# A change to a kernel

A Trainium2 kernel in Tile. Each change is traced through the code before it is run; then its result is given, and at the end why.

## The kernel

This version passes the check below.

~~~python
from contextlib import ExitStack
import concourse.bass as bass
import concourse.tile as tile
from concourse import mybir
from concourse.masks import make_identity
from concourse._compat import with_exitstack
F32 = mybir.dt.float32
F32R = mybir.dt.float32r
BF16 = mybir.dt.bfloat16
I32 = mybir.dt.int32
AF = mybir.ActivationFunctionType
ALU = mybir.AluOpType
AX = mybir.AxisListType
P = 128
LN_EPS = 1e-5
RMS_EPS = 1e-6
KQ_EPS = 1e-6
TOPK = 4
PAD = -3.3e38
TAKEN = -3.0e38
MASK = -1e6
PAR = dict(
    bg=1, fs=2, bs=2, pg=7, pe=5, sv=2, xg=2, hid=2, y=2, xT=2, nf=30.0, nb=24.0, lag_b=2.0, lf=2.0, lb=1.5, parts=(10, 6),
    lag_e=(0.1, 0.1), le=(5.0, 4.0), lag_c=(0.1, 0.1), lc=(4.0, 2.0),
    prep0=0.28, prep=0.06, prep1=0.0, x2_pool=0, lo_pool=(0, 1), h_pool=0, qk4=2, a1=1, half=3, h2=2, yk=2, x=3,
    trickle=6, owed=16, idx=4, sq_act=1,
    va=3, h=3, qk=2, sq=2, hT=2, zT=2, qT=2, kT=2, qd=2, exp_sb=0, pe_bias=8, yn=2, st=2, m1=3, m2=4,
)
def bucket_ranges(n_buckets, max_distance, longest):
    exact = n_buckets // 2
    ratio = max_distance // exact
    los = list(range(exact))
    for b in range(exact, n_buckets):
        d = exact
        while d**exact < ratio ** (b - exact) * exact**exact:
            d += 1
        los.append(d)
    his = los[1:] + [longest]
    return [(lo, min(hi, longest)) for lo, hi in zip(los, his)]
@with_exitstack
def adaln_block(
    ctx: ExitStack,
    tc: tile.TileContext,
    x: bass.AP,
    ln1_w: bass.AP,
    Wq: bass.AP,
    Wk: bass.AP,
    Wv: bass.AP,
    rel_bias: bass.AP,
    scale: bass.AP,
    Wo: bass.AP,
    ln2_w: bass.AP,
    W1: bass.AP,
    W2: bass.AP,
    gate_w: bass.AP,
    w1: bass.AP,
    w3: bass.AP,
    w2: bass.AP,
    e_bias: bass.AP,
    c: bass.AP,
    wmod: bass.AP,
    out: bass.AP,
):
    nc = tc.nc
    B, S, E = x.shape
    H = scale.shape[0]
    D = E // H
    NB = rel_bias.shape[0]
    HID = W1.shape[1]
    NH = HID // P
    NE, _, I = w1.shape
    BG = PAR["bg"]
    sizes = [BG] * (B // BG)
    NG = len(sizes)
    first = [sum(sizes[:g]) for g in range(NG)]
    parts = PAR["parts"]
    NP = len(parts)
    WE = 2 * I + E
    TS = S // P
    MT = BG * TS
    HG = 4
    NHG = H // HG
    VW = 32
    GL = 3 * P - 1
    xf = x.rearrange("b s e -> (b s) e")
    of = out.rearrange("b s e -> (b s) e")
    const = ctx.enter_context(tc.tile_pool(name="const", bufs=1))
    dram = ctx.enter_context(tc.tile_pool(name="dram", bufs=1, space=bass.MemoryType.DRAM))
    dram2 = ctx.enter_context(tc.tile_pool(name="dram2", bufs=2, space=bass.MemoryType.DRAM))
    io = ctx.enter_context(tc.tile_pool(name="io", bufs=1))
    wk = ctx.enter_context(tc.tile_pool(name="wk", bufs=1))
    st = ctx.enter_context(tc.tile_pool(name="st", bufs=PAR["st"]))
    pp = ctx.enter_context(tc.tile_pool(name="pp", bufs=2))
    ps_v = ctx.enter_context(tc.tile_pool(name="ps_v", bufs=1, space=bass.MemoryType.PSUM))
    ps_g = ctx.enter_context(tc.tile_pool(name="ps_g", bufs=PAR["pg"], space=bass.MemoryType.PSUM))
    def misc():
        return ps_g.tile([P, 512], F32, tag="pg", name="misc")
    kept = ctx.enter_context(tc.tile_pool(name="kept", bufs=1))
    setup = ctx.enter_context(ExitStack())
    once = setup.enter_context(tc.tile_pool(name="once", bufs=1))
    def load(out, in_):
        tc.keep_in_program_order(nc.sync.dma_start(out=out, in_=in_))
    def rows(g):
        return slice(first[g] * S, (first[g] + sizes[g]) * S)
    def load_x(g):
        t = io.tile([P, sizes[g] * TS, E], F32, tag="x", name="x_sb", bufs=PAR["x"])
        load(out=t, in_=xf[rows(g), :].rearrange("(i p) e -> p i e", p=P))
        return t
    c_sb = once.tile([B, E], F32, name="c_sb")
    load(out=c_sb, in_=c)
    wmod_sb = once.tile([P, 6 * E], F32, name="wmod_sb")
    load(out=wmod_sb, in_=wmod)
    xs = {0: load_x(0)}
    ln1_col = const.tile([P, 1], F32, name="ln1_col")
    load(out=ln1_col, in_=ln1_w.rearrange("(e o) -> e o", o=1))
    wqkv = once.tile([P, 3, E], F32, name="wqkv")
    for n, w in enumerate((Wq, Wk, Wv)):
        nc.sync.dma_start(out=wqkv[:, n, :], in_=w)
    rb_sb = once.tile([NB, H], F32, name="rb_sb")
    load(out=rb_sb, in_=rel_bias)
    scale_col = once.tile([H, 1], F32, name="scale_col")
    load(out=scale_col, in_=scale.rearrange("(h o) -> h o", o=1))
    scale_bc = const.tile([P, H], F32, name="scale_bc")
    load(out=scale_bc, in_=scale.partition_broadcast(P))
    ident = const.tile([P, P], F32, name="ident")
    make_identity(nc, ident)
    def split_parts(name, src, pool=const):
        hi, lo = (pool.tile(list(src.shape), F32R, name=f"{name}_{part}") for part in ("hi", "lo"))
        tc.keep_in_program_order(nc.scalar.copy(hi, src))
        tc.keep_in_program_order(nc.vector.tensor_tensor(lo, src, hi.bitcast(F32), ALU.subtract))
        return hi, lo
    def product(out, lhs, rhs):
        (lh, ll), (rh, rl) = lhs, rhs
        nc.tensor.matmul(out, ll, rh, start=True, stop=False)
        nc.tensor.matmul(out, lh, rl, start=False, stop=False)
        nc.tensor.matmul(out, lh, rh, start=False, stop=True)
    def filled(shape, value, name, pool=const):
        t = pool.tile(shape, F32, name=name)
        nc.vector.memset(t, value)
        return t
    eps_kq = filled([P, 1], KQ_EPS, "eps_kq")
    ones_col = filled([P, 1], 1.0, "ones_col")
    minus_half = filled([P, MT], -0.5, "minus_half")
    vas = [filled([P, MT, H * (D + 1) + VW - D - 1], 1.0, f"va_{n}") for n in range(PAR["va"])]
    qk4s = []
    for n in range(PAR["qk4"]):
        t = const.tile([P, 2, H, 4, D], F32R, name=f"qk4_{n}")
        nc.vector.memset(t.bitcast(F32), 0.0)
        qk4s.append(t)
    qds = []
    for n in range(PAR["qd"]):
        t = const.tile([P, NHG, HG, P], F32R, name=f"qd_{n}")
        nc.vector.memset(t.bitcast(F32), 0.0)
        qds.append(t)
    ident_r = const.tile([P, P], F32R, name="ident_r")
    nc.vector.tensor_copy(ident_r, ident)
    sc = once.tile([B, E], F32, name="sc")
    nc.scalar.activation(sc, c_sb, AF.Tanh, scale=0.5)
    nc.vector.scalar_tensor_tensor(sc, sc, 1.0, c_sb, ALU.add, ALU.mult)
    nc.vector.tensor_scalar(sc, sc, 0.5, None, ALU.mult)
    pt = misc()
    nc.tensor.transpose(pt[:, :B], sc, ident[:B, :B])
    scT = once.tile([P, B], F32, name="scT")
    nc.vector.tensor_copy(scT, pt[:, :B])
    def clamp_gain(dst, src):
        sign = once.tile(list(src.shape), F32, tag="sign", name="sign")
        nc.vector.tensor_scalar(sign, src, 0.0, 2.0, ALU.is_ge, ALU.mult)
        size = once.tile(list(src.shape), F32, tag="size", name="size")
        nc.vector.tensor_scalar(size, src, -1.0, None, ALU.mult)
        nc.vector.tensor_tensor(size, size, src, ALU.max)
        nc.vector.tensor_scalar(size, size, 0.25, None, ALU.max)
        nc.vector.scalar_tensor_tensor(dst, sign, -1.0, size, ALU.add, ALU.mult)
    halves = [slice(0, 3 * E), slice(3 * E, 6 * E)]
    mods = {}
    def mod_tiles(g):
        return (
            wk.tile([P, sizes[g], 2, E], F32, tag="mod_1", name="mod_1", bufs=PAR["m1"]),
            wk.tile([P, sizes[g], 3, E], F32, tag="mod_2", name="mod_2", bufs=PAR["m2"]),
        )
    mods[0] = mod_tiles(0)
    def rows_of(n, shift, scale, gain, src):
        nc.vector.tensor_copy(shift, src[:, :E])
        nc.vector.tensor_scalar(scale, src[:, E : 2 * E], 1.0, None, ALU.add)
        if gain is not None:
            clamp_gain(gain, src[:, 2 * E : 3 * E])
    for n in range(2):
        for b in range(sizes[0]):
            pt = misc()
            nc.tensor.matmul(
                pt[:, : 3 * E], scT[:, b : b + 1].to_broadcast([P, P]), wmod_sb[:, halves[n]], start=True, stop=True
            )
            m1, m2 = (m[:, b] for m in mods[0])
            rows_of(n, *([m2[:, 1, :], m2[:, 2, :], None] if n else [m1[:, 0, :], m1[:, 1, :], m2[:, 0, :]]), pt)
    mod_a = once.tile([B, 6, E], F32, name="mod_a")
    for n in range(2):
        pt = misc()
        nc.tensor.matmul(pt[:B, : 3 * E], scT, wmod_sb[:, halves[n]], start=True, stop=True)
        rows_of(n, *(mod_a[:, 3 * n + k, :] for k in range(3)), pt[:B])
    mod_d = dram.tile([1, B * 6 * E], F32, name="mod_d")
    load(out=mod_d.rearrange("o (b e) -> (o b) e", b=B), in_=mod_a.rearrange("b k e -> b (k e)"))
    def load_rows(dst, g, k0, k1):
        src = mod_d[:, :]
        load(
            out=dst,
            in_=bass.AP(
                src.tensor, src.offset + (first[g] * 6 + k0) * E, [[0, P], [6 * E, sizes[g]], [1, (k1 - k0) * E]]
            ),
        )
    def load_mod(g):
        mods[g] = mod_tiles(g)
        for m, k0, k1 in zip(mods[g], (0, 2), (2, 5)):
            load_rows(m.rearrange("p b k e -> p b (k e)"), g, k0, k1)
    load_mod(1)
    wqkv_r = split_parts("wqkv", wqkv.rearrange("p n e -> p (n e)"))
    w1a_r = []
    rbT = once.tile([H, NB], F32, name="rbT")
    pt = misc()
    nc.tensor.transpose(pt[:H, :NB], rb_sb, ident[:NB, :NB])
    nc.vector.tensor_scalar(rbT, pt[:H, :NB], scale_col, None, ALU.mult)
    by_dist = once.tile([H, GL], F32, name="by_dist")
    nc.vector.memset(by_dist[:, S - 1 :], 0.0)
    nc.vector.tensor_scalar(by_dist[:, S - 1 :], by_dist[:, S - 1 :], scale_col, MASK, ALU.mult, ALU.add)
    ranges = bucket_ranges(NB, 128, S)
    single = [b for b, (lo, hi) in enumerate(ranges) if hi == lo + 1 == b + 1][-1]
    nc.vector.tensor_copy(by_dist[:, S - 1 - single : S - 1], rbT[:, single:0:-1])
    for b, (lo, hi) in enumerate(ranges):
        if b > single and hi > lo:
            nc.vector.tensor_copy(by_dist[:, S - hi : S - lo], rbT[:, b : b + 1].to_broadcast([H, hi - lo]))
    wall = const.tile([P, NE, WE], F32, name="wall")
    wallf = wall.rearrange("p e w -> p (e w)")
    dist_d = dram.tile([H, GL], F32, name="dist_d")
    load(out=dist_d, in_=by_dist)
    near = PAR["pe_bias"] < 2 * NHG
    eb = [const.tile([P, H, P], F32, name=f"eb_{n}") if n or near else None for n in range(TS)]
    bias_hi, bias_lo = (const.tile([P, H, P], F32R, name=f"bias_{part}") for part in ("hi", "lo"))
    src = dist_d[:, :]
    revs = []
    for n in range(TS):
        rev = wallf[:, n * H * P : (n + 1) * H * P].rearrange("p (h q) -> p h q", q=P)
        load(
            out=rev, in_=bass.AP(src.tensor, src.offset + (TS - 1 - n) * P, [[1, P], [GL, H], [1, P]])
        )
        revs.append(rev)
    xs[1] = load_x(1)
    wo_sb = const.tile([P, E], F32, name="wo_sb")
    load(out=wo_sb, in_=Wo)
    ln2_col = const.tile([P, 1], F32, name="ln2_col")
    load(out=ln2_col, in_=ln2_w.rearrange("(e o) -> e o", o=1))
    w1a_sb = once.tile([P, HID], F32, name="w1a_sb")
    load(out=w1a_sb, in_=W1)
    w2a_sb = const.tile([P, NH, E], F32, name="w2a_sb")
    load(out=w2a_sb, in_=W2.rearrange("(n p) e -> p n e", p=P))
    gate_sb = once.tile([NE, E], F32, name="gate_sb")
    load(out=gate_sb, in_=gate_w)
    ebias_bc = const.tile([P, NE], F32, name="ebias_bc")
    load(out=ebias_bc, in_=e_bias.partition_broadcast(P))
    gateT = const.tile([P, NE], F32, name="gateT")
    groups, g0 = [], 0
    for n in parts:
        groups.append(list(range(g0, g0 + n // BG)))
        g0 += n // BG
    part_of = {g: p for p in range(NP) for g in groups[p]}
    tokens = [n * S for n in parts]
    quads = [(TOPK * t // P + NE - 1 + 3) // 4 for t in tokens]
    assert 4 * max(quads) <= P
    MAXT = max(tokens) // P
    xs_rows = [NE * (P + t) for t in tokens]
    xs_d = [dram.tile([xs_rows[p], E], F32, name=f"xs_{p}") for p in range(NP)]
    ys_d = [dram.tile([4 * quads[p] * P, E], F32, name=f"ys_{p}") for p in range(NP)]
    x2_d = [dram.tile([sizes[g] * S, E], F32, name=f"x2_{g}") for g in range(NG)]
    writers = [[] for _ in range(NP)]
    late = []
    def counted(shape, pattern, base, step, name):
        t = const.tile(shape, F32, name=name)
        nc.gpsimd.iota(t, pattern, base=base, channel_multiplier=step, allow_small_or_imprecise_dtypes=True)
        return t
    zeros = filled([P, E], 0.0, "zeros", once)
    for p in range(NP):
        dst = xs_d[p][:, :]
        ins = nc.scalar.dma_start(
            out=bass.AP(dst.tensor, dst.offset, [[E, P], [(P + tokens[p]) * E, NE], [1, E]]),
            in_=zeros[:, None, :].to_broadcast([P, NE, E]),
        ).ins
        tc.add_to_no_dep_group(f"rows_{p}", ins)
        writers[p].append(ins)
    ends = [counted([P, NE], [[P + t, NE]], P, 0, f"end_{p}") for p, t in enumerate(tokens)]
    base_cols = [counted([NE, 1], [[0, 1]], P, P + t, f"base_{p}") for p, t in enumerate(tokens)]
    steps = counted([P, MAXT], [[P, MAXT]], 0, 0, "steps")
    steps_col = const.tile([P, 2], F32, name="steps_col")
    for n, by in enumerate((1, P)):
        nc.gpsimd.iota(
            steps_col[:, n : n + 1], [[0, 1]], base=0, channel_multiplier=by, allow_small_or_imprecise_dtypes=True
        )
    expert_at = counted([P, NE], [[WE, NE]], 0, 0, "expert_at")
    order = once.tile([P, P], F32, name="order")
    nc.gpsimd.iota(order, [[1, P]], base=0, channel_multiplier=-1, allow_small_or_imprecise_dtypes=True)
    before = const.tile([P, P], BF16, name="before")
    nc.vector.tensor_scalar(before, order, 0.0, None, ALU.is_gt)
    upto = const.tile([NE, 2 * NE], F32, name="upto")
    for n, op in enumerate((ALU.is_ge, ALU.is_gt)):
        nc.vector.tensor_scalar(upto[:, n * NE : (n + 1) * NE], order[:NE, :NE], 0.0, None, op)
    ones_b = const.tile([P, P], BF16, name="ones_b")
    nc.vector.memset(ones_b, 1.0)
    prepared = []
    def prepare():
        for n in range(TS):
            rev = revs[n][:, :, ::-1]
            if eb[n] is not None:
                nc.scalar.activation(eb[n], rev, AF.Exp)
            if n == 0:
                nc.scalar.copy(bias_hi, rev)
                nc.vector.tensor_tensor(bias_lo, rev, bias_hi.bitcast(F32), ALU.subtract)
            yield
        for n, w in enumerate((w1, w3)):
            load(out=wall[:, :, n * I : (n + 1) * I], in_=w.rearrange("e h i -> h e i"))
        load(out=wall[:I, :, 2 * I :], in_=w2.rearrange("e i h -> i e h"))
        pt = misc()
        nc.tensor.transpose(pt[:, :NE], gate_sb, ident[:NE, :NE])
        nc.vector.tensor_copy(gateT, pt[:, :NE])
        w1a_r.extend(split_parts("w1a", w1a_sb))
        yield
        setup.close()
        prepared.append(True)
    def rsqrt(src, eps, name):
        shape = list(src.shape)
        r = st.tile(shape, F32, tag=f"r_{name}", name=f"r_{name}")
        nc.vector.tensor_scalar(r, src, eps, None, ALU.add)
        nc.gpsimd.tensor_tensor(r, r, minus_half[:, : shape[1]], ALU.pow)
        return r
    def ln_stats(src, name):
        NT = src.shape[1]
        s6 = st.tile([P, NT, 6], F32, tag=f"s6_{name}", name=f"s6_{name}")
        mv = st.tile([P, NT, 2], F32, tag=f"mv_{name}", name=f"mv_{name}")
        for i in range(NT):
            nc.vector.bn_stats(s6[:, i, :], src[:, i, :])
            nc.vector.bn_aggr(mv[:, i, :], s6[:, i, :])
        return mv, rsqrt(mv[:, :, 1], LN_EPS, name)
    def mean_square_r(src, name):
        NT = src.shape[1]
        ss = st.tile([P, NT], F32, tag=f"ss_{name}", name=f"ss_{name}")
        for i in range(NT):
            sq = st.tile([P, E], F32, tag="sq_junk", name="sq_junk")
            nc.scalar.activation(sq, src[:, i, :], AF.Square, scale=E**-0.5, accum_out=ss[:, i : i + 1])
        return rsqrt(ss, RMS_EPS, name)
    def transposed(src):
        pt = misc()
        for i in range(src.shape[1]):
            nc.tensor.transpose(pt[:, i * P : (i + 1) * P], src[:, i, :], ident)
        return pt
    def scaled_parts(src, scale, name):
        hi, lo = (wk.tile(list(src.shape), F32R, tag=f"{name}_{part}", name=f"{name}_{part}", bufs=PAR[name]) for part in ("hi", "lo"))
        nc.scalar.activation(hi, src, AF.Copy, scale=scale)
        nc.vector.scalar_tensor_tensor(lo, src, scale, hi.bitcast(F32), ALU.mult, ALU.subtract)
        return hi, lo
    fronts, routed, done = {}, {}, {}
    def front(g):
        x_sb = xs.pop(g)
        va = vas[g % PAR["va"]]
        vh = va[:, :, : H * (D + 1)].rearrange("p i (h v) -> p i h v", v=D + 1)
        mod, mod2 = mods.pop(g)
        NT = sizes[g] * TS
        T = NT * P
        if g + 2 < NG:
            load_mod(g + 2)
            xs[g + 2] = load_x(g + 2)
        mv, rstd = ln_stats(x_sb, "ln1")
        yield 1
        h = wk.tile([P, NT, E], F32, tag="h", name="h", bufs=PAR["h"])
        for i in range(NT):
            b = i // TS
            (nc.gpsimd if PAR["h_pool"] else nc.vector).scalar_tensor_tensor(
                h[:, i, :], x_sb[:, i, :], mv[:, i, 0:1], mod[:, b, 1, :], ALU.subtract, ALU.mult
            )
            nc.vector.scalar_tensor_tensor(
                h[:, i, :], h[:, i, :], rstd[:, i : i + 1], mod[:, b, 0, :], ALU.mult, ALU.add
            )
        yield 1
        r1 = mean_square_r(h, "rms1")
        pt = transposed(h)
        hT = scaled_parts(pt[:, :T], ln1_col, "hT")
        yield 1
        qk = wk.tile([P, NT, 2 * H, D], F32, tag="qk", name="qk", bufs=PAR["qk"])
        ss = st.tile([P, NT, 2 * H], F32, tag="ss_kq", name="ss_kq")
        for i in range(NT):
            pt = misc()
            product(pt[:, : 3 * E], [t[:, i * P : (i + 1) * P] for t in hT], wqkv_r)
            nc.scalar.activation(
                qk[:, i].rearrange("p h d -> p (h d)"), pt[:, : 2 * E], AF.Copy, scale=r1[:, i : i + 1]
            )
            v_in = pt[:, 2 * E : 3 * E].rearrange("p (h d) -> p h d", d=D)
            nc.scalar.activation(vh[:, i, :, :D], v_in, AF.Copy, scale=r1[:, i : i + 1])
            sq = wk.tile([P, 2 * H, D], F32, tag="sq", name="sq", bufs=PAR["sq"])
            if PAR["sq_act"]:
                nc.scalar.activation(
                    sq.rearrange("p h d -> p (h d)"), pt[:, : 2 * E], AF.Square, scale=r1[:, i : i + 1]
                )
            else:
                nc.gpsimd.tensor_tensor(sq, qk[:, i], qk[:, i], ALU.mult)
            yield 1
            nc.vector.tensor_reduce(ss[:, i], sq, AX.X, ALU.add)
        qkf = qk.rearrange("p i h d -> p (i h) d")
        yield 1
        rkq = st.tile([P, NT, 2 * H], F32, tag="rkq", name="rkq")
        nc.scalar.activation(rkq, ss, AF.Sqrt, bias=eps_kq)
        yield 1
        nc.vector.reciprocal(rkq, rkq)
        nc.vector.tensor_tensor(
            rkq[:, :, :H], rkq[:, :, :H], scale_bc[:, None, :].to_broadcast([P, NT, H]), ALU.mult
        )
        nc.vector.tensor_tensor(
            qkf, qkf, rkq.rearrange("p i h -> p (i h)")[:, :, None].to_broadcast([P, NT * 2 * H, D]), ALU.mult
        )
        yield 1
        qds_, kTs = {}, {}
        def split(i):
            qk4 = qk4s[i % PAR["qk4"]]
            src = qk[:, i].rearrange("p (n h) d -> p n h d", n=2)
            nc.scalar.copy(qk4[:, 0, :, 0:2, :], src[:, 0, :, None, :].to_broadcast([P, H, 2, D]))
            nc.scalar.copy(qk4[:, 1, :, 0:3:2, :], src[:, 1, :, None, :].to_broadcast([P, H, 2, D]))
            for n, at in ((0, 2), (1, 1)):
                (nc.gpsimd if n in PAR["lo_pool"] else nc.vector).tensor_tensor(
                    qk4[:, n, :, at, :], src[:, n], qk4[:, n, :, 0, :].bitcast(F32), ALU.subtract
                )
        def turn(i, n):
            name = ("qT", "kT")[n]
            turned = wk.tile([P, NHG, P], F32R, tag=name, name=name, bufs=PAR[name])
            pt = misc()
            for hg in range(NHG):
                nc.tensor.matmul(
                    pt[:, hg * P : (hg + 1) * P],
                    qk4s[i % PAR["qk4"]][:, n, hg * HG : (hg + 1) * HG].rearrange("p h c d -> p (h c d)"), ident_r,
                    start=True, stop=True,
                )
            nc.scalar.copy(turned, pt.rearrange("p (g t) -> p g t", t=P))
            if n:
                kTs[i] = turned
            else:
                qds_[i] = qds[(g * TS + i) % PAR["qd"]]
                for r in range(HG):
                    rows = slice(r * 4 * D, (r + 1) * 4 * D)
                    nc.sync.dma_start(out=qds_[i][rows, :, r, :].bitcast(F32), in_=turned[rows].bitcast(F32))
        yn = wk.tile([P, NT, H, D], F32, tag="yn", name="yn", bufs=PAR["yn"])
        def weights(b, hg, kt, qt):
            ps = misc()
            pe = pp.tile([P, HG, P], F32, tag="pe", name="pe", bufs=PAR["pe"])
            pef = pe.rearrange("p r q -> p (r q)")
            heads = slice(hg * HG, (hg + 1) * HG)
            on_pe = kt == qt and 2 * hg + kt < PAR["pe_bias"]
            if on_pe:
                for part in (bias_hi, bias_lo):
                    nc.tensor.matmul(
                        ps, ident_r, part[:, heads].rearrange("p h q -> p (h q)"), start=part is bias_hi, stop=False
                    )
            nc.tensor.matmul(
                ps, kTs[b * TS + kt][:, hg], qds_[b * TS + qt][:, hg].rearrange("p r q -> p (r q)"),
                start=not on_pe, stop=True,
            )
            if on_pe:
                nc.scalar.activation(pef, ps, AF.Exp)
            else:
                bias = eb[qt - kt][:, heads].rearrange("p r q -> p (r q)")
                mid = pef if PAR["exp_sb"] else ps
                nc.scalar.activation(mid, ps, AF.Exp)
                nc.vector.tensor_tensor(pef, mid, bias, ALU.mult)
            return pe
        def values(b, hg, pv, pes):
            for (kt, qt), pe in pes.items():
                for r in range(HG):
                    c0 = (hg * HG + r) * (D + 1)
                    nc.tensor.matmul(
                        pv[r * VW : (r + 1) * VW, hg % 2, qt * P : (qt + 1) * P],
                        va[:, b * TS + kt, c0 : c0 + VW], pe[:, r, :],
                        start=kt == 0, stop=kt == qt,
                    )
        def divided(b, hg, sv):
            pt = misc()
            ptv = pt.rearrange("p (i h v) -> p i h v", i=TS, v=VW)
            for i in range(TS):
                for n in range(2):
                    nc.tensor.transpose(
                        pt[:, (2 * i + n) * P : (2 * i + n + 1) * P], sv[:, n, i * P : (i + 1) * P], ident
                    )
            rs = st.tile([P, TS, 2 * HG], F32, tag="rs", name="rs")
            nc.vector.tensor_scalar(rs, ptv[:, :, :, D], 1e-36, None, ALU.max)
            nc.vector.reciprocal(rs, rs)
            h0 = (hg - 1) * HG
            nc.vector.tensor_tensor(
                yn[:, b * TS : (b + 1) * TS, h0 : h0 + 2 * HG, :], ptv[:, :, :, :D],
                rs[:, :, :, None].to_broadcast([P, TS, 2 * HG, D]), ALU.mult,
            )
        for i in range(TS):
            split(i)
            yield 1
            turn(i, 0)
            yield 0.5
            turn(i, 1)
            yield 0.5
        ahead = [(split, (i,)) if n < 0 else (turn, (i, n)) for i in range(TS, NT) for n in (-1, 0, 1)]
        todo = []
        for b in range(sizes[g]):
            for hg in range(NHG):
                pes = {}
                for kt, qt in ((0, 0), (0, 1), (1, 1)):
                    pes[kt, qt] = weights(b, hg, kt, qt)
                    yield 0.7
                    if ahead:
                        f, a = ahead.pop(0)
                        f(*a)
                        yield 0.7
                    if todo:
                        f, a = todo.pop(0)
                        f(*a)
                        yield 0.7
                if hg % 2 == 0:
                    pv = ps_v.tile([P, 2, S], F32, tag="pv", name="pv")
                todo.append((values, (b, hg, pv, pes)))
                if hg % 2:
                    def saved(b, hg, pv):
                        sv = pp.tile([P, 2, S], F32, tag="sv", name="sv", bufs=PAR["sv"])
                        nc.scalar.copy(sv, pv)
                        todo.append((divided, (b, hg, sv)))
                    todo.append((saved, (b, hg, pv)))
        while todo:
            f, a = todo.pop(0)
            f(*a)
            yield 0.7
        pt = misc()
        for kt in range(TS):
            for b in range(sizes[g]):
                nc.tensor.matmul(
                    pt[b * VW : b * VW + 1, :E], ones_col, vh[:, b * TS + kt, :, :D], start=(kt == 0), stop=(kt == TS - 1)
                )
        for b in range(sizes[g]):
            nc.vector.tensor_scalar_mul(
                yn[:1, b * TS].rearrange("p h d -> p (h d)"), pt[b * VW : b * VW + 1, :E], 1.0 / S
            )
        fronts[g] = x_sb, mod2, h, yn
        yield 1
    def temp(name, shape):
        return wk.tile(shape, F32, tag="half", name=name, bufs=PAR["half"])
    def back(g):
        x_sb, mod, h, yn = fronts.pop(g)
        NT = sizes[g] * TS
        T = NT * P
        pt = transposed(yn.rearrange("p i h d -> p i (h d)"))
        yT = temp("yT", [P, T])
        nc.scalar.copy(yT, pt[:, :T])
        yield 1
        pt = misc()
        for i in range(NT):
            nc.tensor.matmul(pt[:, i * E : (i + 1) * E], yT[:, i * P : (i + 1) * P], wo_sb, start=True, stop=True)
        y = temp("y", [P, NT, E])
        nc.vector.tensor_tensor(
            y.rearrange("p i e -> p (i e)"), pt[:, :T], h.rearrange("p i e -> p (i e)"), ALU.add
        )
        yield 1
        pt = transposed(y)
        zT = scaled_parts(pt[:, :T], ln2_col, "zT")
        r2 = mean_square_r(y, "rms2")
        yield 1
        x2 = temp("x2", [P, NT, E])
        for b in range(sizes[g]):
            a1 = wk.tile([P, NH, S], F32, tag="a1", name="a1", bufs=PAR["a1"])
            for n in range(0, NH, 2):
                pt = misc()
                for k in range(2):
                    product(
                        pt[:, k * S : (k + 1) * S], [t[:, (n + k) * P : (n + k + 1) * P] for t in w1a_r],
                        [t[:, b * S : (b + 1) * S] for t in zT],
                    )
                nc.scalar.activation(a1[:, n : n + 2, :].rearrange("p n t -> p (n t)"), pt, AF.Relu)
                yield 1
            pt = misc()
            for i in range(TS):
                for n in range(NH):
                    nc.tensor.matmul(
                        pt[:, i * E : (i + 1) * E], a1[:, n, i * P : (i + 1) * P], w2a_sb[:, n, :],
                        start=(n == 0), stop=(n == NH - 1),
                    )
            part = x2[:, b * TS : (b + 1) * TS, :]
            for i in range(TS):
                t = b * TS + i
                nc.vector.scalar_tensor_tensor(
                    x2[:, t, :], pt[:, i * E : (i + 1) * E], r2[:, t : t + 1], y[:, t, :], ALU.mult, ALU.add
                )
            (nc.gpsimd if PAR["x2_pool"] else nc.vector).tensor_tensor(part, part, mod[:, b, 0:1, :].to_broadcast([P, TS, E]), ALU.mult)
            yield 1
        (nc.gpsimd if PAR["x2_pool"] else nc.vector).tensor_tensor(x_sb, x2, x_sb, ALU.add)
        x2 = x_sb
        nc.sync.dma_start(out=x2_d[g].rearrange("(i p) e -> p i e", p=P), in_=x2)
        mv, rstd = ln_stats(x2, "ln2")
        yield 1
        h2 = wk.tile([P, NT, E], F32, tag="h2", name="h2", bufs=PAR["h2"])
        for i in range(NT):
            b = i // TS
            nc.vector.scalar_tensor_tensor(
                h2[:, i, :], x2[:, i, :], mv[:, i, 0:1], mod[:, b, 2, :], ALU.subtract, ALU.mult
            )
            nc.vector.scalar_tensor_tensor(
                h2[:, i, :], h2[:, i, :], rstd[:, i : i + 1], mod[:, b, 1, :], ALU.mult, ALU.add
            )
            yield 0.5
        pt = transposed(h2)
        h2T = temp("h2T", [P, T])
        nc.scalar.copy(h2T, pt[:, :T])
        yield 1
        pt = misc()
        for i in range(NT):
            nc.tensor.matmul(pt[:, i * NE : (i + 1) * NE], h2T[:, i * P : (i + 1) * P], gateT, start=True, stop=True)
        s = st.tile([P, NT, NE], F32, tag="s", name="s")
        sf = s.rearrange("p i e -> p (i e)")
        nc.scalar.activation(sf, pt[:, : NT * NE], AF.Exp, scale=-1.0)
        nc.vector.tensor_scalar(sf, sf, 1.0, None, ALU.add)
        nc.vector.reciprocal(sf, sf)
        v = st.tile([P, NT, NE + 4], F32, tag="v", name="v")
        nc.gpsimd.memset(v[:, :, NE:], PAD)
        nc.vector.tensor_tensor(v[:, :, :NE], s, ebias_bc[:, None, :].to_broadcast([P, NT, NE]), ALU.add)
        yield 1
        top = st.tile([P, NT, 8], F32, tag="top", name="top")
        for i in range(NT):
            nc.vector.max(top[:, i, :], v[:, i, :])
        nc.vector.memset(top[:, :, TOPK:], PAD)
        vr = st.tile([P, NT, NE + 4], F32, tag="vr", name="vr")
        for i in range(NT):
            nc.vector.match_replace(vr[:, i, :], top[:, i, :], v[:, i, :], TAKEN)
        yield 1
        p = part_of[g]
        sel = st.tile([P, NT, NE], BF16, tag="sel", name="sel")
        nc.vector.tensor_tensor(sel, v[:, :, :NE], vr[:, :, :NE], ALU.not_equal)
        pt = misc()
        nc.tensor.matmul(pt[:, : NT * NE], before, sel.rearrange("p i e -> p (i e)"), start=True, stop=False)
        for i in range(1, NT):
            nc.tensor.matmul(
                pt[:, i * NE : NT * NE], ones_b, sel[:, i - 1 : i, :].to_broadcast([P, NT - i, NE]),
                start=False, stop=(i == NT - 1),
            )
        for i in range(NT):
            nc.tensor.matmul(pt[:, NT * NE : (NT + 1) * NE], ones_b, sel[:, i, :], start=(i == 0), stop=(i == NT - 1))
        slot = kept.tile([P, NT, NE], F32, name=f"slot_{g}")
        nc.vector.tensor_tensor(
            slot, pt[:, : NT * NE].rearrange("p (i e) -> p i e", e=NE),
            ends[p][:, None, :].to_broadcast([P, NT, NE]), ALU.add,
        )
        nc.vector.tensor_tensor(ends[p], ends[p], pt[:, NT * NE : (NT + 1) * NE], ALU.add)
        nc.vector.tensor_tensor(slot, slot, sel, ALU.mult)
        yield 1
        tops, idx = places(slot, NT, f"slots_{g}")
        for i in range(NT):
            for k in range(TOPK):
                rows_out.append((p, h2[:, i, :], idx[:, i, k : k + 1]))
        hit = wk.tile([P, NT, TOPK, NE], F32, tag="hit", name="hit")
        nc.vector.tensor_tensor(
            hit, slot[:, :, None, :].to_broadcast([P, NT, TOPK, NE]),
            tops[:, :, :TOPK, None].to_broadcast([P, NT, TOPK, NE]), ALU.is_equal,
        )
        nc.vector.tensor_tensor(hit, hit, s[:, :, None, :].to_broadcast([P, NT, TOPK, NE]), ALU.mult)
        w = kept.tile([P, NT, TOPK], F32, name=f"weights_{g}")
        nc.vector.tensor_reduce(w, hit, AX.X, ALU.add)
        yield 1
        tot = st.tile([P, NT], F32, tag="tot", name="tot")
        nc.vector.tensor_reduce(tot, w, AX.X, ALU.add)
        nc.vector.reciprocal(tot, tot)
        nc.vector.tensor_scalar(tot, tot, 0.5, None, ALU.mult)
        nc.vector.tensor_tensor(w, w, tot[:, :, None].to_broadcast([P, NT, TOPK]), ALU.mult)
        routed[g] = slot, w
        yield 1
    rows_out = []
    def scatter():
        p, row, at = rows_out.pop(0)
        ins = nc.gpsimd.indirect_dma_start(
            out=xs_d[p][:, :], out_offset=bass.IndirectOffsetOnAxis(ap=at, axis=0), in_=row, in_offset=None
        ).ins
        tc.declare_no_dep(ins, group=f"rows_{p}", reason="each token has a row of its own with each expert")
        tc.add_to_no_dep_group(f"rows_{p}", ins)
        writers[p].append(ins)
    def places(src, NT, name):
        tops = st.tile([P, NT, 8], F32, tag="tops", name="tops")
        for i in range(NT):
            nc.vector.max(tops[:, i, :], src[:, i, :])
        idx = st.tile([P, NT, TOPK], I32, tag="idx", name=name, bufs=PAR["idx"])
        nc.vector.tensor_copy(idx, tops[:, :, :TOPK])
        return tops, idx
    def tables(p):
        end = ends[p]
        pt = misc()
        nc.tensor.matmul(pt[:NE, :1], end, ident[:, 0:1], start=True, stop=True)
        count = st.tile([NE, 1], F32, tag="count", name="count")
        nc.vector.tensor_tensor(count, pt[:NE, :1], base_cols[p], ALU.subtract)
        more = st.tile([NE, MAXT], F32, tag="more", name="more")
        nc.vector.tensor_scalar(more, steps[:NE, :], count, None, ALU.is_lt)
        tiles = st.tile([NE, 1], F32, tag="tiles", name="tiles")
        nc.vector.tensor_reduce(tiles, more, AX.X, ALU.add)
        pt = misc()
        nc.tensor.matmul(pt[:, : 2 * NE], tiles.to_broadcast([NE, P]), upto, start=True, stop=True)
        shift = kept.tile([P, NE], F32, name=f"shift_{p}")
        nc.vector.scalar_tensor_tensor(shift, pt[:, :NE], -float(P), end, ALU.mult, ALU.add)
        own = st.tile([P, NE], F32, tag="own", name="own")
        nc.vector.tensor_scalar(own, pt[:, NE : 2 * NE], steps_col[:, 0:1], None, ALU.is_le)
        nc.vector.scalar_tensor_tensor(own, pt[:, :NE], steps_col[:, 0:1], own, ALU.is_gt, ALU.mult)
        pick = st.tile([P, 2, NE], F32, tag="pick", name="pick")
        nc.vector.scalar_tensor_tensor(pick[:, 0, :], shift, steps_col[:, 1:2], own, ALU.add, ALU.mult)
        nc.vector.tensor_tensor(pick[:, 1, :], own, expert_at, ALU.mult)
        tab = st.tile([P, 2], F32, tag="tab", name="tab")
        nc.vector.tensor_reduce(tab, pick, AX.X, ALU.add)
        pt = misc()
        for n in range(2):
            nc.tensor.matmul(pt[:1, n * P : (n + 1) * P], tab[:, n : n + 1], ident, start=True, stop=True)
        at = kept.tile([1, 2 * P], I32, name=f"at_{p}")
        nc.vector.tensor_copy(at, pt[:1, : 2 * P])
        return shift, at
    TQ = 4
    shifts = {}
    def experts(p):
        if not late:
            late.append(ctx.enter_context(tc.tile_pool(name="ex", bufs=2)))
        ex = late[0]
        shift, at = tables(p)
        while rows_out and rows_out[0][0] == p:
            scatter()
        shifts[p] = shift
        yield 1
        NQ = quads[p]
        reason = "the table holds the offsets of experts and of rows in the buffer alone"
        def offsets(n, q, engine, most):
            a = n * P + q * TQ
            return nc.values_load_multi_w_load_instructions(
                at[:1, a : a + TQ], engines=[engine], min_val=0, max_val=most, skip_runtime_bounds_check_because=reason
            )[1]
        xg, xT, hid, aT = {}, {}, {}, {}
        def fetch(q):
            xg[q] = ex.tile([P, TQ, E], F32, tag="xg", name="xg", bufs=PAR["xg"])
            for k, v in enumerate(offsets(0, q, mybir.EngineType.SP, xs_rows[p] - P)):
                ins = nc.sync.dma_start(out=xg[q][:, k, :], in_=xs_d[p][bass.ds(v, P), :]).ins
                for w in writers[p]:
                    tc.add_manual_dep(
                        ins, w.name, mybir.DependencyInfo(mybir.DependencyClass.Sync, mybir.DependencyReason.DATA),
                        reason="it reads rows of any of them",
                    )
        def turn(q):
            pt = transposed(xg.pop(q))
            xT[q] = ex.tile([P, TQ * P], F32, tag="xT", name="xT", bufs=PAR["xT"])
            nc.scalar.copy(xT[q], pt)
        at_pe = {}
        def up(q, half):
            if not half:
                at_pe[q] = offsets(1, q, mybir.EngineType.PE, (NE - 1) * WE)
                hid[q] = ex.tile([P, TQ, I], F32, tag="hid", name="hid", bufs=PAR["y"])
            pt = misc()
            for k in range(2):
                j = 2 * half + k
                nc.tensor.matmul(
                    pt[:, 2 * k * I : (2 * k + 2) * I], xT[q][:, j * P : (j + 1) * P],
                    wallf[:, bass.ds(at_pe[q][j], 2 * I)], start=True, stop=True,
                )
            gu = pt[:, : 4 * I].rearrange("p (k n i) -> p n k i", n=2, i=I)
            a = hid[q][:, 2 * half : 2 * half + 2, :]
            nc.scalar.activation(a, gu[:, 0], AF.Tanh, scale=0.5)
            nc.vector.scalar_tensor_tensor(a, a, 1.0, gu[:, 0], ALU.add, ALU.mult)
            nc.vector.tensor_tensor(a, a, gu[:, 1], ALU.mult)
        def turn_back(q):
            pt = misc()
            for k in range(TQ):
                nc.tensor.transpose(pt[:I, k * P : (k + 1) * P], hid[q][:, k, :], ident)
            aT[q] = ex.tile([I, TQ * P], F32, tag="aT", name="aT", bufs=PAR["y"])
            nc.scalar.copy(aT[q], pt[:I, :])
        def down(q):
            pt = misc()
            for k in range(TQ):
                nc.tensor.matmul(
                    pt[:, k * E : (k + 1) * E], aT[q][:, k * P : (k + 1) * P],
                    wallf[:I, bass.ds(at_pe[q][k] + 2 * I, E)], start=True, stop=True,
                )
            y = ex.tile([P, TQ, E], F32, tag="y", name="y", bufs=PAR["y"])
            nc.scalar.copy(y.rearrange("p k e -> p (k e)"), pt)
            nc.sync.dma_start(
                out=ys_d[p][q * TQ * P : (q + 1) * TQ * P, :].rearrange("(k p) e -> p k e", p=P), in_=y
            )
        for q in range(min(2, NQ)):
            fetch(q)
        for q in range(NQ + 3):
            if q + 2 < NQ:
                fetch(q + 2)
            if q < NQ:
                turn(q)
            yield 1
            for half in range(2):
                if 0 <= q - 1 < NQ:
                    up(q - 1, half)
                yield 1
            if 0 <= q - 2 < NQ:
                turn_back(q - 2)
            yield 1
            if 0 <= q - 3 < NQ:
                down(q - 3)
            yield 1
        done[p] = True
    def combine(p):
        ex = late[0]
        for g in groups[p]:
            slot, w = routed.pop(g)
            NT = sizes[g] * TS
            x2 = ex.tile([P, NT, E], F32, tag="x2", name="x2", bufs=2)
            nc.sync.dma_start(out=x2, in_=x2_d[g].rearrange("(i p) e -> p i e", p=P))
            gain = ex.tile([P, sizes[g], E], F32, tag="gain", name="gain", bufs=1)
            load_rows(gain, g, 5, 6)
            place = st.tile([P, NT, NE], F32, tag="place", name="place")
            nc.vector.tensor_tensor(place, slot, shifts[p][:, None, :].to_broadcast([P, NT, NE]), ALU.subtract)
            nc.vector.scalar_tensor_tensor(place, slot, 0.0, place, ALU.is_gt, ALU.mult)
            _, idx = places(place, NT, f"places_{g}")
            yield 1
            o = ex.tile([P, NT, E], F32, tag="o", name="o", bufs=1)
            for i in range(NT):
                yk = ex.tile([P, TOPK, E], F32, tag="yk", name="yk", bufs=PAR["yk"])
                for k in range(TOPK):
                    nc.gpsimd.indirect_dma_start(
                        out=yk[:, k, :], out_offset=None, in_=ys_d[p][:, :],
                        in_offset=bass.IndirectOffsetOnAxis(ap=idx[:, i, k : k + 1], axis=0),
                    )
                yield 1
                nc.vector.tensor_scalar_mul(o[:, i, :], yk[:, 0, :], w[:, i, 0:1])
                for k in range(1, TOPK):
                    nc.vector.scalar_tensor_tensor(
                        o[:, i, :], yk[:, k, :], w[:, i, k : k + 1], o[:, i, :], ALU.mult, ALU.add
                    )
                yield 1
            for b in range(sizes[g]):
                part = o[:, b * TS : (b + 1) * TS, :]
                nc.vector.tensor_tensor(part, part, gain[:, b : b + 1, :].to_broadcast([P, TS, E]), ALU.mult)
            nc.vector.tensor_tensor(x2, o, x2, ALU.add)
            nc.sync.dma_start(out=of[rows(g), :].rearrange("(i p) e -> p i e", p=P), in_=x2)
            yield 1
    def stream(part, groups, needs, lag, length, steps):
        for g in groups:
            start = g + lag
            done = late = 0.0
            while needs is not None and g not in needs:
                yield start + late
                late += 0.01
            gen = part(g)
            while True:
                yield start + max(late, length * done / steps)
                step = next(gen, 0)
                if step == 0:
                    break
                done += step
    def behind(part, ready, start, length, steps):
        for p in range(NP):
            done = late = 0.0
            while not ready(p):
                yield start[p] + late
                late += 0.01
            gen = part(p)
            while True:
                yield start[p] + max(late, length[p] * done / steps[p])
                step = next(gen, 0)
                if step == 0:
                    break
                done += step
    def once_prepared():
        gen = prepare()
        k = 0
        while True:
            yield PAR["prep0"] + PAR["prep"] * k + (k > 1) * PAR["prep1"]
            if next(gen, gen) is gen:
                break
            k += 1
    start_e = [groups[p][-1] + PAR["lag_b"] + PAR["lb"] + PAR["lag_e"][p] for p in range(NP)]
    start_c = [start_e[p] + PAR["le"][p] + PAR["lag_c"][p] for p in range(NP)]
    streams = [once_prepared()]
    streams += [
        stream(front, range(n, NG, PAR["fs"]), None, 0.0, PAR["lf"], PAR["nf"]) for n in range(PAR["fs"])
    ]
    streams += [
        stream(back, range(n, NG, PAR["bs"]), fronts, PAR["lag_b"], PAR["lb"], PAR["nb"]) for n in range(PAR["bs"])
    ]
    streams += [
        behind(experts, lambda p: all(g in routed for g in groups[p]) and prepared, start_e, PAR["le"], [5 * q + 16 for q in quads]),
        behind(combine, lambda p: p in done, start_c, PAR["lc"], [10 * len(groups[p]) for p in range(NP)]),
    ]
    due = [next(s) for s in streams]
    turns = 0
    while min(due) < 1e9:
        n = due.index(min(due))
        turns += 1
        if rows_out and (turns % PAR["trickle"] == 0 or len(rows_out) > PAR["owed"]):
            scatter()
        due[n] = next(streams[n], 1e9)
_INS = [
    "L0_attn_x", "L0_attn_ln1_w", "L0_attn_Wq", "L0_attn_Wk", "L0_attn_Wv", "L0_attn_rel_bias",
    "L0_attn_scale", "L0_attn_Wo", "L0_attn_ln2_w", "L0_attn_W1", "L0_attn_W2", "L0_ffn_gate_w",
    "L0_ffn_w1", "L0_ffn_w3", "L0_ffn_w2", "L0_ffn_e_bias", "L0_c", "L0_wmod",
]
_OUTS = [((16, 256, 128), "float32")]
def kernel(**inputs):
    import numpy as _np
    import concourse.bacc as _bacc
    import concourse.tile as _tile
    from concourse import mybir as _mybir
    from concourse.bass_utils import run_bass_kernel_spmd as _run
    nc = _bacc.Bacc("TRN2", target_bir_lowering=False, num_devices=1)
    arrays, args = {}, []
    for name in _INS:
        a = _np.ascontiguousarray(inputs[name])
        arrays[f"in_{name}_dram"] = a
        args.append(nc.dram_tensor(f"in_{name}_dram", a.shape, _mybir.dt.from_np(a.dtype), kind="ExternalInput").ap())
    for i, (shape, dtype) in enumerate(_OUTS):
        dt = _mybir.dt.from_np(_np.dtype(dtype))
        args.append(nc.dram_tensor(f"out_{i}_dram", shape, dt, kind="ExternalOutput").ap())
    with _tile.TileContext(nc) as tc:
        adaln_block(tc, *args)
    r = _run(nc, [arrays], core_ids=[0])
    got = tuple(r.results[0][f"out_{i}_dram"] for i in range(len(_OUTS)))
    return got[0]
~~~

## The check

Each version is built for the chip and then run in the instruction-level simulator with its race detector on. The run must end, and the outputs must be finite and agree with the reference within bounds. A version can fail by a data race, a semaphore race, a deadlock, NaN or inf, wrong values, a read of memory that it has not written, or a refusal by the build. The simulator fills memory that was never written with NaN and refuses most reads of bytes that still belong to an earlier tile. Tile gives a tile its slot at its first write; tiles of one tag take their slots in the order in which the code first writes them, while other ready work may be reordered; a deadlock over slots is found when the kernel is built. The race detector takes semaphore waits and drains, with what follows from them, as order. Queue order serves between TensorE's matmuls and transposes, except in the row-tile case below; on another engine it does not order a compute instruction's write after an earlier compute instruction's read, whatever the distance. It also counts as data races, when nothing orders them, two engines on one PSUM bank and 32-partition quadrant, reads included; two matmuls from different row tiles of one tiling mode into one bank and quadrant; and two Pool instructions in which different Q7 cores both read or both write the same 16 partitions, the cores being counted from each operand's start partition. A wait on an engine's compute instruction covers its earlier compute instructions. Most reads of SBUF or PSUM bytes last written under another tensor's name are refused, padding included.

## Change 1, to the kernel above

~~~diff
--- before.py
+++ after.py
@@ -20,11 +20,11 @@
 TAKEN = -3.0e38
 MASK = -1e6
 PAR = dict(
-    bg=1, fs=2, bs=2, pg=7, pe=5, sv=2, xg=2, hid=2, y=2, xT=2, nf=30.0, nb=24.0, lag_b=2.0, lf=2.0, lb=1.5, parts=(10, 6),
+    bg=1, fs=2, bs=2, pg=7, pe=5, sv=2, xg=2, hid=2, y=2, xT=2, nf=12.0, nb=24.0, lag_b=2.5, lf=2.0, lb=1.5, parts=(10, 6),
     lag_e=(0.1, 0.1), le=(5.0, 4.0), lag_c=(0.1, 0.1), lc=(4.0, 2.0),
     prep0=0.28, prep=0.06, prep1=0.0, x2_pool=0, lo_pool=(0, 1), h_pool=0, qk4=2, a1=1, half=3, h2=2, yk=2, x=3,
     trickle=6, owed=16, idx=4, sq_act=1,
-    va=3, h=3, qk=2, sq=2, hT=2, zT=2, qT=2, kT=2, qd=2, exp_sb=0, pe_bias=8, yn=2, st=2, m1=3, m2=4,
+    va=3, h=3, qk=2, sq=2, hT=2, zT=2, qT=4, kT=4, q_act=(0,), ats=1, lag_a=1.5, la=1.2, na=21.0, exp_sb=0, pe_bias=8, yn=2, st=2, m1=3, m2=4,
 )
 def bucket_ranges(n_buckets, max_distance, longest):
     exact = n_buckets // 2
@@ -147,11 +147,10 @@
         t = const.tile([P, 2, H, 4, D], F32R, name=f"qk4_{n}")
         nc.vector.memset(t.bitcast(F32), 0.0)
         qk4s.append(t)
-    qds = []
-    for n in range(PAR["qd"]):
-        t = const.tile([P, NHG, HG, P], F32R, name=f"qd_{n}")
-        nc.vector.memset(t.bitcast(F32), 0.0)
-        qds.append(t)
+    parity = const.tile([P, 2], F32, name="parity")
+    for r in range(HG):
+        for n in range(2):
+            nc.vector.memset(parity[r * 4 * D : (r + 1) * 4 * D, n : n + 1], float(r % 2 == n))
     ident_r = const.tile([P, P], F32R, name="ident_r")
     nc.vector.tensor_copy(ident_r, ident)
     sc = once.tile([B, E], F32, name="sc")
@@ -352,8 +351,8 @@
         nc.scalar.activation(hi, src, AF.Copy, scale=scale)
         nc.vector.scalar_tensor_tensor(lo, src, scale, hi.bitcast(F32), ALU.mult, ALU.subtract)
         return hi, lo
-    fronts, routed, done = {}, {}, {}
-    def front(g):
+    preps, fronts, routed, done = {}, {}, {}, {}
+    def prepared_batch(g):
         x_sb = xs.pop(g)
         va = vas[g % PAR["va"]]
         vh = va[:, :, : H * (D + 1)].rearrange("p i (h v) -> p i h v", v=D + 1)
@@ -411,7 +410,7 @@
             qkf, qkf, rkq.rearrange("p i h -> p (i h)")[:, :, None].to_broadcast([P, NT * 2 * H, D]), ALU.mult
         )
         yield 1
-        qds_, kTs = {}, {}
+        qTs, kTs = {}, {}
         def split(i):
             qk4 = qk4s[i % PAR["qk4"]]
             src = qk[:, i].rearrange("p (n h) d -> p n h d", n=2)
@@ -422,8 +421,6 @@
                     qk4[:, n, :, at, :], src[:, n], qk4[:, n, :, 0, :].bitcast(F32), ALU.subtract
                 )
         def turn(i, n):
-            name = ("qT", "kT")[n]
-            turned = wk.tile([P, NHG, P], F32R, tag=name, name=name, bufs=PAR[name])
             pt = misc()
             for hg in range(NHG):
                 nc.tensor.matmul(
@@ -431,15 +428,28 @@
                     qk4s[i % PAR["qk4"]][:, n, hg * HG : (hg + 1) * HG].rearrange("p h c d -> p (h c d)"), ident_r,
                     start=True, stop=True,
                 )
-            nc.scalar.copy(turned, pt.rearrange("p (g t) -> p g t", t=P))
+            ptv = pt.rearrange("p (g t) -> p g t", t=P)
             if n:
-                kTs[i] = turned
+                kTs[i] = wk.tile([P, NHG, P], F32R, tag="kT", name="kT", bufs=PAR["kT"])
+                nc.scalar.copy(kTs[i], ptv)
             else:
-                qds_[i] = qds[(g * TS + i) % PAR["qd"]]
-                for r in range(HG):
-                    rows = slice(r * 4 * D, (r + 1) * 4 * D)
-                    nc.sync.dma_start(out=qds_[i][rows, :, r, :].bitcast(F32), in_=turned[rows].bitcast(F32))
-        yn = wk.tile([P, NT, H, D], F32, tag="yn", name="yn", bufs=PAR["yn"])
+                qTs[i] = wk.tile([P, NHG, 2, P], F32R, tag="qT", name="qT", bufs=PAR["qT"])
+                for k in range(2):
+                    if k in PAR["q_act"]:
+                        nc.scalar.activation(qTs[i][:, :, k, :], ptv, AF.Copy, scale=parity[:, k : k + 1])
+                    else:
+                        nc.vector.tensor_scalar(qTs[i][:, :, k, :], ptv, parity[:, k : k + 1], None, ALU.mult)
+        for i in range(NT):
+            split(i)
+            yield 1
+            turn(i, 1)
+            yield 0.5
+            turn(i, 0)
+            yield 0.5
+        preps[g] = x_sb, mod2, h, va, vh, qTs, kTs
+    def attend(g):
+        x_sb, mod2, h, va, vh, qTs, kTs = preps.pop(g)
+        yn = wk.tile([P, sizes[g] * TS, H, D], F32, tag="yn", name="yn", bufs=PAR["yn"])
         def weights(b, hg, kt, qt):
             ps = misc()
             pe = pp.tile([P, HG, P], F32, tag="pe", name="pe", bufs=PAR["pe"])
@@ -451,10 +461,12 @@
                     nc.tensor.matmul(
                         ps, ident_r, part[:, heads].rearrange("p h q -> p (h q)"), start=part is bias_hi, stop=False
                     )
-            nc.tensor.matmul(
-                ps, kTs[b * TS + kt][:, hg], qds_[b * TS + qt][:, hg].rearrange("p r q -> p (r q)"),
-                start=not on_pe, stop=True,
-            )
+            for n in range(2):
+                rows = slice(n * 8 * D, (n + 1) * 8 * D)
+                nc.tensor.matmul(
+                    ps[:, 2 * n * P : 2 * (n + 1) * P], kTs[b * TS + kt][rows, hg],
+                    qTs[b * TS + qt][rows, hg].rearrange("p r q -> p (r q)"), start=not on_pe, stop=n == 1 or not on_pe,
+                )
             if on_pe:
                 nc.scalar.activation(pef, ps, AF.Exp)
             else:
@@ -488,14 +500,6 @@
                 yn[:, b * TS : (b + 1) * TS, h0 : h0 + 2 * HG, :], ptv[:, :, :, :D],
                 rs[:, :, :, None].to_broadcast([P, TS, 2 * HG, D]), ALU.mult,
             )
-        for i in range(TS):
-            split(i)
-            yield 1
-            turn(i, 0)
-            yield 0.5
-            turn(i, 1)
-            yield 0.5
-        ahead = [(split, (i,)) if n < 0 else (turn, (i, n)) for i in range(TS, NT) for n in (-1, 0, 1)]
         todo = []
         for b in range(sizes[g]):
             for hg in range(NHG):
@@ -503,10 +507,6 @@
                 for kt, qt in ((0, 0), (0, 1), (1, 1)):
                     pes[kt, qt] = weights(b, hg, kt, qt)
                     yield 0.7
-                    if ahead:
-                        f, a = ahead.pop(0)
-                        f(*a)
-                        yield 0.7
                     if todo:
                         f, a = todo.pop(0)
                         f(*a)
@@ -868,7 +868,10 @@
     start_c = [start_e[p] + PAR["le"][p] + PAR["lag_c"][p] for p in range(NP)]
     streams = [once_prepared()]
     streams += [
-        stream(front, range(n, NG, PAR["fs"]), None, 0.0, PAR["lf"], PAR["nf"]) for n in range(PAR["fs"])
+        stream(prepared_batch, range(n, NG, PAR["fs"]), None, 0.0, PAR["lf"], PAR["nf"]) for n in range(PAR["fs"])
+    ]
+    streams += [
+        stream(attend, range(n, NG, PAR["ats"]), preps, PAR["lag_a"], PAR["la"], PAR["na"]) for n in range(PAR["ats"])
     ]
     streams += [
         stream(back, range(n, NG, PAR["bs"]), fronts, PAR["lag_b"], PAR["lb"], PAR["nb"]) for n in range(PAR["bs"])
~~~

### Trace

1. The hunks in order.
- `PAR`: `nf` 30→12, `lag_b` 2.0→2.5, `qT` and `kT` slots 2→4, `qd` removed; new `q_act=(0,)`, `ats`, `lag_a`, `la`, `na`.
- `qds` const tiles removed; new const tile `parity` [128, 2], filled by eight VectorE memsets.
- `front` becomes `prepared_batch`; new dict `preps`.
- `qds_` renamed `qTs`.
- `turn`: `turned` removed; `kTs[i]` copied from PSUM; `qTs[i]` [P, NHG, 2, P] F32R written by one ScalarE and one VectorE instruction from PSUM `ptv`; four DMAs removed. The split/turn loop moves here; `attend` begins and allocates `yn`.
- `weights`: one matmul into `ps` becomes two, on partition slices `rows`, into column halves of `ps`.
- The old split/turn loop and `ahead` are removed.
- Streams: `prepared_batch` and `attend` replace `front`.

2. Shapes. The output (16, 256, 128) gives B=16, S=256, E=128, TS=2, NT=2. In `turn`, `pt.rearrange("p (g t) -> p g t", t=P)` on a [128, 512] tile has 4 groups and was copied to [P, NHG, P], so NHG=4, H=16, D=8. Then `4 * D` is 32 and `8 * D` is 64.

3. `parity`. For r=0..3 the memsets cover partitions 0:32, 32:64, 64:96, 96:128, each starting on a quadrant, for both columns. Column 0 is 1, 0, 1, 0 by quadrant and column 1 is 0, 1, 0, 1. All 256 elements are written under the name `parity` before `turn` reads them, and Tile orders that read.

4. `qTs[i]`. Slice k=0 is written by `nc.scalar.activation(... scale=parity[:, 0:1])`, k=1 by `nc.vector.tensor_scalar`. Together they cover all [P, 4, 2, 128] elements. Both read the same PSUM bank, from two engines. Is that a collision? Both are accesses of the one tile `pt`, and Tile serializes two different engines on one bank within a tensor, so a semaphore stands between them. The VectorE instruction has one PSUM tensor input and an SBUF pointer scalar, which is legal. F32R outputs from both engines also occur in `scaled_parts`; whether the builder restricts `tensor_scalar` further is not in the printed lines.

5. Arithmetic of the new product. In `turn`, output partition is (h c d): head r of the group sits on partitions 32r..32r+31. For n=0, `rows` = 0:64 holds heads 0 and 1. Slice k=0 keeps head 0 and zeroes head 1; k=1 does the reverse. Output columns 0:128 are head 0, and 128:256 head 1. For n=1, `rows` = 64:128 holds heads 2 and 3, and columns 256:384 and 384:512 receive them. This equals the old block-diagonal layout, so the sums intended are right.

6. Accumulation bits. With `pe_bias=8`, `2*hg + kt` is at most 7, so `on_pe` is true for (0,0) and (1,1) and false for (0,1).
- `on_pe`: `bias_hi` with start writes all 512 columns, `bias_lo` adds, then both new matmuls have `start=False` and add on their halves. Bits are set on all columns, so the sums hold.
- Not `on_pe`: n=0 starts, clears the bank's bits, writes 0:256; n=1 starts, clears the bits again, writes 256:512. The Trainium skill, "PSUM — Partial Sum Buffer", states that a first matmul clears bits and leaves data, and nothing accumulates afterwards. Values survive.

7. Row tiles. The n=0 matmul takes `kTs[..][0:64, hg]` ([64, 128]) and `qTs[..][0:64, hg]` ([64, 256]); n=1 takes the same from partition 64. The Trainium skill, "TensorE: Matmul & The Clock Gate", states that the row tile position follows the partition where the operands start and that matmuls in distinct row groups run concurrently. So these are row tiles 0 and 64 of one 64×128 mode.

8. Where they write. `ps = misc()` is `[P, 512]` F32, 2048 bytes per partition, one bank. n=0 writes `ps[:, 0:256]`, bytes 0–1023; n=1 writes `ps[:, 256:512]`, bytes 1024–2047. Both have M=128 and touch all four quadrants of that bank. The PSUM page states that different row tiles cannot access one bank at the same time and that software must synchronise them; disjoint columns do not help.

9. Does anything order the pair? They are neighbours on TensorE, issued back to back in `for n in range(2)`. Their output columns are disjoint, and n=1 reads nothing n=0 produces. Tile gives two TensorE instructions queue order only, and the check does not accept queue order across row tiles. Any wait of n=1 concerns `kTs` and `qTs`, written by ScalarE and VectorE before n=0 was issued, so it cannot follow from n=0's completion. No line adds a dependency or a separate tile. The pair is a bank conflict at the first call, `weights(0, 0, 0, 0)` of g=0, and again in all 12 calls per batch up to (hg=3, kt=1, qt=1) of g=15. The old matmul used all 128 rows; `values` differs by column tile, with output partitions `r * VW`, and keeps row 0.

10. Build-time order: are `bias_hi` and `eb[1]` traced before their first read? `prepare` writes them at dues 0.28 and 0.34. `attend(0)` starts at 0 + 1.5 and needs `preps[0]`, set at about due 2.0. The writers come first.

11. Slots. `prepared_batch(g)` yields 8 units before the loop and 4 in it, 12 = `nf`, and spans g to g+2; `kT` and `qT` writes fall at about g+1.5 to g+1.9. `attend(g)` starts at about g+2 and runs until about g+2.7 or later; the single stream takes one batch after another. Four slots hold two batches: batch g+2 writes `kT` at g+3.5, after the last `weights` of g.
- `va` (3): batch g+3 writes at about g+3.5, after `attend(g)`.
- `x` (3): `load_x(g+3)` is traced at g+1 and waits for `back(g)`'s last read of `x_sb`, around g+3.2. In the old timing the load was also traced before that read; the wait grows. A later SP DMA that `back(g)` depends on, held behind the load, would close a cycle, and `keep_in_program_order` chains only `load` calls. The load feeds `prepared_batch(g+3)` at g+3, whose first VectorE work is traced slightly ahead of `back(g)`'s middle; other ready work may be reordered. A slot deadlock is possible and not shown.
- `h` (3): batch g+3 writes at about g+3.2, `back(g)` reads `h` in its second step, at about g+2.8 to g+3. This closes with little margin.

12. Space. Removed: `qds` 2 × 8192 bytes, old `qT` and `kT` 2 × 2048 each, 24576 in all. Added: `qT` 4 × 4096, `kT` 4 × 2048, 24576, plus `parity`. The total is practically unchanged.

13. Removed blocks. The four DMAs per query tile go with their waits on `turned` and `qds`; neither exists now. `ahead` was empty, since NT = TS. `qk4s[i % 2]` is shared by both `prepared_batch` streams: batch g splits and turns in g+1.3 to g+2, batch g+1 begins at g+2.3, so the traces do not interleave.

14. Weighing. The row-tile pair of steps 7 to 9 is a conflict on every schedule and is met at the first `weights` call. A slot deadlock from the new lags or a refusal of the 64-row F32R operands would come earlier, at the build, but is only possible. The forecast is a data race on the `ps` bank.

Verdict before the run: it fails with a data race (chance of passing: 9 in 100).

### Result

The version failed with a data race.

~~~text
PsumBankConflict: PSUM bank conflict (core 0): PE WRITE(misc_474) and the earlier PE WRITE(misc_474) both use PSUM bank 6, partitions 0-31, and nothing orders them: the earlier instruction is PE instruction #42 and engine PE is only synchronized with PE instructions through #28. PSUM collision: two Tensor Engine matmuls from different row tiles (stationary operands at SBUF partitions 0 and 64, tiling mode 64x128) write the same PSUM bank quadrant (partitions 0-127 and 0-127) without ordering. The PE array runs different row tiles of one tiling mode concurrently; on trn2 this is NRT error 1004 (PSUM_COLLISION) at 4 or more fp32 columns per matmul and silently wrong sums at 1-2 columns.
Prior Instruction I-478 :  PE Matmult wait:S[DVE_49]>=111 out=[dt.float32@misc_474_set:[[512, 128], [1, 256]]] in=[dt.float32r@qT_424_set:[[1024, 64], [1, 256]], dt.float32r@kT_407_set:[[512, 64], [1, 128]]] start_tensor_calc=False stop_tensor_calc=False tile_size=(64, 128) tile_position=(0, 0) 
Current Instruction I-479 :  PE Matmult out=[dt.float32@misc_474_set+256:[[512, 128], [1, 256]]] in=[dt.float32r@qT_424_set+65536:[[1024, 64], [1, 256]], dt.float32r@kT_407_set+32768:[[512, 64], [1, 128]]] start_tensor_calc=False stop_tensor_calc=True tile_size=(64, 128) tile_position=(64, 0)  update:S[PE_49]+=4
~~~

## Trying a fix

Steps 7 to 9 found it: in `weights`, I-478 at `tile_position` (0, 0) and I-479 at (64, 0) write columns 0 to 255 and 256 to 511 of `misc_474`, one bank. A PSUM tile per row tile separates them and keeps the 64-row products.

~~~diff
--- before.py
+++ after.py
@@ -452,27 +452,28 @@
         yn = wk.tile([P, sizes[g] * TS, H, D], F32, tag="yn", name="yn", bufs=PAR["yn"])
         def weights(b, hg, kt, qt):
-            ps = misc()
             pe = pp.tile([P, HG, P], F32, tag="pe", name="pe", bufs=PAR["pe"])
-            pef = pe.rearrange("p r q -> p (r q)")
-            heads = slice(hg * HG, (hg + 1) * HG)
             on_pe = kt == qt and 2 * hg + kt < PAR["pe_bias"]
-            if on_pe:
-                for part in (bias_hi, bias_lo):
-                    nc.tensor.matmul(
-                        ps, ident_r, part[:, heads].rearrange("p h q -> p (h q)"), start=part is bias_hi, stop=False
-                    )
             for n in range(2):
+                ps = misc()
+                pef = pe[:, 2 * n : 2 * (n + 1)].rearrange("p r q -> p (r q)")
+                heads = slice(hg * HG + 2 * n, hg * HG + 2 * (n + 1))
+                if on_pe:
+                    for part in (bias_hi, bias_lo):
+                        nc.tensor.matmul(
+                            ps[:, : 2 * P], ident_r, part[:, heads].rearrange("p h q -> p (h q)"),
+                            start=part is bias_hi, stop=False,
+                        )
                 rows = slice(n * 8 * D, (n + 1) * 8 * D)
                 nc.tensor.matmul(
-                    ps[:, 2 * n * P : 2 * (n + 1) * P], kTs[b * TS + kt][rows, hg],
-                    qTs[b * TS + qt][rows, hg].rearrange("p r q -> p (r q)"), start=not on_pe, stop=n == 1 or not on_pe,
+                    ps[:, : 2 * P], kTs[b * TS + kt][rows, hg],
+                    qTs[b * TS + qt][rows, hg].rearrange("p r q -> p (r q)"), start=not on_pe, stop=True,
                 )
-            if on_pe:
-                nc.scalar.activation(pef, ps, AF.Exp)
-            else:
-                bias = eb[qt - kt][:, heads].rearrange("p r q -> p (r q)")
-                mid = pef if PAR["exp_sb"] else ps
-                nc.scalar.activation(mid, ps, AF.Exp)
-                nc.vector.tensor_tensor(pef, mid, bias, ALU.mult)
+                if on_pe:
+                    nc.scalar.activation(pef, ps[:, : 2 * P], AF.Exp)
+                else:
+                    bias = eb[qt - kt][:, heads].rearrange("p r q -> p (r q)")
+                    mid = pef if PAR["exp_sb"] else ps[:, : 2 * P]
+                    nc.scalar.activation(mid, ps[:, : 2 * P], AF.Exp)
+                    nc.vector.tensor_tensor(pef, mid, bias, ALU.mult)
             return pe
         def values(b, hg, pv, pes):
~~~

Each row tile now writes its own bank, and a bank is reused only after its readers. The 128-row bias matmuls belong to another tiling mode; none was reported against I-478. The bank total stays seven for `pg` and one for `pv`, while each `weights` call takes two `misc` tiles, both released within the call. Columns, heads and start flags match half by half. What remains is a fault hidden by the first, or a slot cycle in the new order. Chance of passing: 85 in 100.

The patched version passed the check.

The run confirms the separation: each half of `weights` has its own `misc()` tile, so the two row tiles no longer meet in one bank; it was not run on a chip. This cures the fault without ordering the products. It gives up one tile and one `AF.Exp` activation for four heads: each call now takes two PSUM tiles and two activations, and the bias matmuls and bias multiplies are halved in width and doubled in number. A wait between the products would also serve.

## Why change 1 failed

The rule comes from the Trainium skill, "PSUM — Partial Sum Buffer": matmuls from different row tiles may not use one bank at once, and software must keep them apart. The original matmul used all 128 rows, so there was no second row tile. A chip would meet the fault too: 256 columns exceed the 4 at which that page reports error 1004 (not run).

The trace in hindsight. Steps 7 to 9 decided it, by the right cause.

Step 11 has two false times. "until about g+2.7 or later": `attend` yields 20 × 0.7 + 1 = 15 units and ends near g + 1.5 + 1.2 × 15/21 ≈ g+2.36. "at about g+2.8 to g+3": `back(g)` starts at g+2.5 and reads `h` at g + 2.5 + 1.5/24 ≈ g+2.56, so the margin is wider. "around g+3.2" was a guess, since `HID` is not printed. Step 11 also says that `keep_in_program_order` chains only `load` calls; that holds among the SP DMAs, but `split_parts` wraps its `nc.scalar.copy` and `nc.vector.tensor_tensor` in it too.

The build finished, which settles the doubts in steps 4, 11 and 14: no slot deadlock, no refusal of the 64-row F32R operands. The patched version keeps those lags and slots, and it passed.

To carry over. When a matmul is split along its contraction partitions, check each piece's operand start partition against the bank it writes: pieces from different row tiles of one mode that write the same bank and quadrant need separate banks, a wait or an explicit drain, even on disjoint columns.
